# Transformer block with linear attention, squared-ReLU feed-forward and spike counts

A Trainium2 kernel in raw Bass, and a series of changes to it. Each change is traced through the code, then its result is given.

The kernel takes 16 groups of 512 tokens, two groups to a batch, through attention without a softmax, a squared-ReLU feed-forward layer and a residual that adds spike counts. Operands of the large products are split into a float32r high half (ACT) and a low half (DVE or Pool), and the tensor engine multiplies the halves into PSUM banks. Spike counts are found by comparing the feed-forward output with five precomputed thresholds. Five engine programs run in one block, each stepping over the groups with work for neighbouring groups interleaved, while the sync engine loads and stores. Buffers are reused by slot (four for `xs`, `x1` and `rstd1`, two for `qT`, a single `kv_scaled`), and counted semaphores order accesses, including many between instructions of one engine.

## The inputs

The reference program's inputs, by name, type and shape:

~~~text
L0_attn_x: float32 [8, 1024, 256]
L0_attn_wq: float32 [64, 256]
L0_attn_wk: float32 [64, 256]
L0_attn_wv: float32 [64, 256]
L0_attn_wo: float32 [256, 64]
L0_ffn_W_fc: float32 [1024, 256]
L0_ffn_W_proj: float32 [256, 1024]
~~~

## The kernel

This version passes the check below. Parts that the changes do not touch are left out, as marked.

~~~python
import concourse.bass as bass
from concourse import mybir
from contextlib import ExitStack
import math
import numpy as np
BATCHES, SEQ, EMB, HEAD, HID = 8, 1024, 256, 64, 1024
P = 128
GROUP = 512
TILES = GROUP // P
GROUPS = BATCHES * SEQ // GROUP
PER_BATCH = SEQ // GROUP
EC = EMB // P
FC = HID // P
GE = TILES * EMB
RING = 4
EPS = 1e-5
ATT_SCALE = math.sqrt(3.0 / HEAD)
BETA, THRESHOLD, NUM_STEPS = 0.9, 1.0, 5
UNROLL = 4
def spike_counts(y):
    y, one = np.float32(y), np.float32(1.0)
    mem, count = np.float32(0.0), 0
    for _ in range(NUM_STEPS):
        reset = one if mem > np.float32(THRESHOLD) else np.float32(0.0)
        mem = np.float32(np.float32(np.float32(BETA) * mem) + y) - reset * np.float32(THRESHOLD)
        count += int(mem > np.float32(THRESHOLD))
    return count
def spike_thresholds():
    found = []
    for n in range(1, NUM_STEPS + 1):
        low, high = (int(np.float32(v).view(np.int32)) for v in (0.01, 4.0))
        while high - low > 1:
            mid = (low + high) // 2
            if spike_counts(np.int32(mid).view(np.float32)) >= n:
                high = mid
            else:
                low = mid
        found.append(float(np.int32(low).view(np.float32)))
    return found
def build(nc, x, w_kv, w_qq, w_o, w_up, w_down, out):
    f32, f32r = mybir.dt.float32, mybir.dt.float32r
    ACT, ALU = mybir.ActivationFunctionType, mybir.AluOpType
    THETA = spike_thresholds()
# ... lines 44 to 46 left out
    with ExitStack() as ctx:
        def sb(name, shape, dt=f32):
            return ctx.enter_context(nc.sbuf_tensor(name, shape, dt))
        def bank(name):
            return ctx.enter_context(nc.psum_tensor(name, [P, 512], f32))
        def sem(name):
            return ctx.enter_context(nc.semaphore(name))
# ... lines 54 to 93 left out
        def by_matmul(r, n):
            return isinstance(r, int) and n < 3
        def turn_banks(n):
            return (work_ps, hid_ps, y_ps)[n]
        def x_turned(r, n, k):
            if by_matmul(r, n):
                return turn_banks(n)[k][:, :]
            return x2n[:, k * GROUP:(k + 1) * GROUP]
        def turn2_banks(r, n):
            return {0: y_ps}.get(n, work_ps) if isinstance(r, int) else work_ps
        def q_bank(r, n):
            return {0: work_ps[1], 2: y_ps[1]}.get(n, work_ps[0]) if isinstance(r, int) else work_ps[0]
        def kv_bank(r, n):
            return {1: y_ps[0]}.get(n, kv_ps) if isinstance(r, int) else kv_ps
# ... lines 108 to 128 left out
        kvT_done, kvT_ready = sem("kvT_done"), sem("kvT_ready")
        kv_turned, kv_in_scale, kv_high, kv_ready = sem("kv_turned"), sem("kv_in_scale"), sem("kv_high"), sem("kv_ready")
        q_done, q_high, q_rest, q_ready = sem("q_done"), sem("q_high"), sem("q_rest"), sem("q_ready")
        energy_done, energy_out, energy_ready = sem("energy_done"), sem("energy_out"), sem("energy_ready")
        eo_done, eo_high, eo_ready = sem("eo_done"), sem("eo_high"), sem("eo_ready")
# ... lines 134 to 139 left out
        def counted(r, first, per_round):
            assert first > 0 or isinstance(r, int), first
            return r * per_round + first
        def upto(r, n, per=1, plus=0):
            return counted(r, per * n + plus, per * UNROLL)
        def upto_batches(r, n):
            return counted(r, n // PER_BATCH, UNROLL // PER_BATCH)
        def upto_slot(r, n):
            return counted(r, 16 * (n // RING + 1), 16 * UNROLL // RING)
        BLOCK_LOADS = 16 * 4 * EC
        BY_MATMUL = 3
        def steps(eng, step):
            for i in range(GROUPS + 1):
                step(0, i)
        def there(r, n):
            return not isinstance(r, int) or 0 <= n < GROUPS
        def is_first(r, i):
            return isinstance(r, int) and i == 0
        def is_last(r, n):
            return isinstance(r, int) and n == GROUPS - 1
        def lane(r, n, which):
            return 1 if isinstance(r, int) and n == 1 else which
        def closes_batch(n):
            return n % PER_BATCH == PER_BATCH - 1
        block = ctx.enter_context(nc.Block())
        @block.sync
        def _(sp):
            def load(r, n):
                if there(r, n - RING):
                    sp.wait_ge(x1_ready, upto(r, n - RING + 1))
                sp.dma_start(xs[:, n % RING, :], x_d[r * UNROLL + n, :, :]).then_inc(x_loaded[n % RING], 16)
            def load_blocks(r, n):
                if not isinstance(r, int) or n > BY_MATMUL:
                    sp.wait_ge(x_turn, upto(r, n - BY_MATMUL))
                for i in range(4):
                    for k in range(EC):
                        dst = x_block[32 * i:32 * (i + 1), k * GROUP:(k + 1) * GROUP]
                        sp.dma_start(dst.rearrange("q (t b e) -> q t b e", t=TILES, b=4), x_blocks[r * UNROLL + n, i, k])\
                            .then_inc(x_block_loaded, 16)
            def store(r, n):
                sp.wait_ge(out_ready, upto(r, n + 1, 2))
                sp.dma_start(out_d[r * UNROLL + n, :, :], x1[:, n % RING, :]).then_inc(x1_free[n % RING], 16)
            def store_last(first, end):
                sp.wait_ge(last_step, end * (NUM_STEPS + 1))
                n, cols = GROUPS - 1, slice(first * EMB, end * EMB)
                sp.dma_start(out_d[n, :, cols], x1[:, n % RING, cols]).then_inc(x1_free[n % RING], 16)
            def step(r, i):
                if there(r, i + RING) and not (isinstance(r, int) and i < 0):
                    load_blocks(r, i + RING)
                if there(r, i + RING + 1):
                    load(r, i + RING + 1)
                if there(r, i - 1):
                    store(r, i - 1)
            sp.dma_start(wkv_raw[:, :], w_kv).then_inc(w_loaded["kv"], 16)
            for pair, loaded in enumerate((first_pair_loaded, x_loaded[0])):
                cols = slice(pair * GE // 2, (pair + 1) * GE // 2)
                sp.dma_start(xs[:, 0, cols], x_d[0, :, cols]).then_inc(loaded, 16)
            sp.dma_start(wqq_raw[:, :], w_qq).then_inc(w_loaded["qq"], 16)
            load(0, 1)
            sp.dma_start(wup_raw, w_up).then_inc(w_loaded["up"], 16)
            sp.dma_start(wdn_raw, w_down).then_inc(w_loaded["down"], 16)
            sp.dma_start(wo2[:, :], w_o).then_inc(w_loaded["o"], 16)
            load(0, 2)
            load(0, 3)
            load_blocks(0, 3)
            for i in range(-1, GROUPS):
                step(0, i)
            store_last(0, 2)
            store_last(2, 3)
            store_last(3, 4)
            for n, s in enumerate(x1_free):
                sp.wait_ge(s, 16 * (GROUPS // RING + 1 + 2 * (n == (GROUPS - 1) % RING)))
        @block.gpsimd
        def _(pool):
            nc.gpsimd.memset(ident[:, :], 0.0).then_inc(ident_zero, 1)
            nc.gpsimd.memset(averager[:, :], 1.0 / EMB).then_inc(averager_ready, 1)
            nc.gpsimd.memset(neg_half[:, :], -0.5).then_inc(half_ready, 1)
            pool.wait_ge(ident_zero, 1)
# ... lines 218 to 220 left out
            def inverse_deviation(r, n, which):
                pool.wait_ge(moments_ready[which], upto(r, n + 1))
                b = lane(r, n, which)
                power = rstd2[:, :] if which else rstd1[:, n % RING, :]
                nc.gpsimd.tensor_tensor(power, ve[b][:, :], neg_half[:, :], ALU.pow)\
                    .then_inc(rstd_ready[which], 1)
            def low_half_of_weights(out_high, raw, high, low, ready, h):
                pool.wait_ge(out_high, h + 1)
                chunks = slice(h * high.shape[1] // 2, (h + 1) * high.shape[1] // 2)
                nc.gpsimd.tensor_tensor(low[:, chunks, :], raw.rearrange("p (k n) -> p k n", k=low.shape[1])[:, chunks, :],
                                        high[:, chunks, :].bitcast(f32), ALU.subtract).then_inc(ready, 1)
            def x_low_half(r, n):
                for k in range(EC):
                    pool.wait_ge(xT_high, upto(r, n, EC, k + 1))
                    last = nc.gpsimd.tensor_tensor(xT_l[:, n % 2, k, :], x_turned(r, n, k),
                                                   xT_h[:, n % 2, k, :].bitcast(f32), ALU.subtract)
                last.then_inc(xT_ready, 1)
            def low_half(r, i, c):
                pool.wait_ge(hid_high, upto(r, i, FC, c + 1))
                nc.gpsimd.tensor_tensor(hid_l[:, i % 2, c, :], hid[:, c % 4, :], hid_h[:, i % 2, c, :].bitcast(f32),
                                        ALU.subtract).then_inc(hid_ready, 1)
            def step(r, i):
                for c in range(FC):
                    if c == (1 if is_first(r, i) else 4) and there(r, i + 3):
                        inverse_deviation(r, 2 if is_first(r, i) else i + 3, 0)
                    if c == 4 and there(r, i + 1):
                        inverse_deviation(r, i + 1, 1)
                    if c == 2 and there(r, i + 3) and not is_first(r, i):
                        x_low_half(r, i + 3)
                    if there(r, i):
                        low_half(r, i, c)
                if is_first(r, i):
                    inverse_deviation(r, 3, 0)
            inverse_deviation(0, 0, 0)
            inverse_deviation(0, 1, 0)
            low_half_of_weights(wup_high, wup_raw, wup_h, wup_l, wup_ready, 0)
# ... lines 257 to 259 left out
            inverse_deviation(0, 0, 1)
            steps(pool, step)
        @block.scalar
        def _(act):
            def high_half_of_weights(centred, raw, high, out_high):
                act.wait_ge(centred, 1)
                nc.scalar.activation(high[:, :, :], raw, ACT.Copy).then_inc(out_high, 1)
            def half_of_columns(loaded, raw, high, out_high, h):
                act.wait_ge(loaded, 16)
                chunks = slice(h * high.shape[1] // 2, (h + 1) * high.shape[1] // 2)
                nc.scalar.activation(high[:, chunks, :], raw.rearrange("p (k n) -> p k n", k=high.shape[1])[:, chunks, :],
                                     ACT.Copy).then_inc(out_high, 1)
            def rectify(r, i, c):
                act.wait_ge(up_done, upto(r, i, FC, c + 1))
                if there(r, i - 1) or c > 1:
                    act.wait_ge(hid_done, upto(r, i, FC, c - 1))
                nc.scalar.activation(relu[:, c % 2, :], hid_ps[c % 2][:, :], ACT.Relu).then_inc(relu_done, 1)
            def square(r, i, c):
                act.wait_ge(relu_done, upto(r, i, FC, c + 1))
                if there(r, i - 1) or c > 3:
                    act.wait_ge(hid_ready, upto(r, i, FC, c - 3))
                nc.scalar.activation(hid[:, c % 4, :], relu[:, c % 2, :], ACT.Square).then_inc(hid_done, 1)
            def high_half(r, i, c):
                act.wait_ge(hid_done, upto(r, i, FC, c + 1))
                nc.scalar.activation(hid_h[:, i % 2, c, :], hid[:, c % 4, :], ACT.Copy).then_inc(hid_high, 1)
            def kvT_out(r, n):
                act.wait_ge(kvT_done, upto(r, n + 1))
                if there(r, n - 1):
                    act.wait_ge(kv_turned, upto(r, n))
                nc.scalar.activation(kvT[:, :], kv_bank(r, n)[:, :], ACT.Copy).then_inc(kvT_ready, 1)
            def kv_high_half(r, n):
                act.wait_ge(kv_in_scale, upto(r, n + 1))
                if there(r, n - 1):
                    act.wait_ge(energy_done, upto(r, n))
                src = kv_scaled[:, :].rearrange("p (a d) -> p a d", d=HEAD)
                dst = kv[:, :, :, 0, :].rearrange("p t s d -> p (t s) d")
                nc.scalar.activation(dst, src, ACT.Copy).then_inc(kv_high, 1)
            def q_high_half(r, n):
                act.wait_ge(q_done, upto(r, n + 1))
                if there(r, n - 2):
                    act.wait_ge(att_done, upto(r, n - 1))
                nc.scalar.activation(qT[0:HEAD, n % 2, :], q_bank(r, n)[0:HEAD, :], ACT.Copy).then_inc(q_high, 1)
            def energy_first_half(r, n):
                act.wait_ge(energy_done, upto(r, n + 1))
                if there(r, n - PER_BATCH):
                    act.wait_ge(energy_ready, upto_batches(r, n - 1))
                nc.scalar.activation(energy_half[:, :], e_ps[:, 0:HEAD], ACT.Copy, scale=ATT_SCALE)\
                    .then_inc(energy_out, 1)
            def eo_high_half(r, n):
                act.wait_ge(eo_done, upto_batches(r, n + 1))
                if there(r, n - 2):
                    act.wait_ge(att_done, upto(r, n - 1))
                nc.scalar.activation(eo_h[:, :], e_ps[:, 0:EMB], ACT.Copy).then_inc(eo_high, 1)
            def xT_high_half(r, n):
                if by_matmul(r, n):
                    act.wait_ge(first_x_turn, n + 1)
                else:
                    act.wait_ge(x_turn, upto(r, n + 1 - BY_MATMUL))
                if there(r, n - 2):
                    act.wait_ge(q_done, upto(r, n - 1))
                for k in range(EC):
                    nc.scalar.activation(xT_h[:, n % 2, k, :], x_turned(r, n, k), ACT.Copy).then_inc(xT_high, 1)
            def x2T_high_half(r, n):
                act.wait_ge(x2n_turned, upto(r, n + 1))
                if there(r, n - 2):
                    act.wait_ge(up_done, upto(r, n - 1, FC))
                for k in range(EC):
                    nc.scalar.activation(x2T_h[:, n % 2, k, :], turn2_banks(r, n)[k][:, :], ACT.Copy).then_inc(x2T_high, 1)
            def first_step():
                for c in range(FC):
                    rectify(0, 0, c)
                    if c:
                        high_half(0, 0, c - 1)
                    square(0, 0, c)
                    if c == 0:
                        xT_high_half(0, 2)
                        xT_high_half(0, 3)
                    if c == 2:
                        kvT_out(0, 2)
                    if c == 3:
                        q_high_half(0, 2)
                    if c == 4:
                        kv_high_half(0, 2)
                    if c == 6:
                        kvT_out(0, 3)
                        x2T_high_half(0, 1)
                high_half(0, 0, FC - 1)
                kv_high_half(0, 3)
            def step(r, i):
                if is_first(r, i):
                    first_step()
                    return
                for c in range(FC):
                    if there(r, i):
                        rectify(r, i, c)
                        if c:
                            high_half(r, i, c - 1)
                        square(r, i, c)
                    if c == 0 and there(r, i + 2):
                        q_high_half(r, i + 2)
                    if there(r, i + 2) and closes_batch(i + 2):
                        if c == 1:
                            energy_first_half(r, i + 2)
                        if c == 2:
                            eo_high_half(r, i + 2)
                    if c == 1 and there(r, i + 3):
                        xT_high_half(r, i + 3)
                    if c == 6 and there(r, i + 3):
                        kvT_out(r, i + 3)
                    if c == 6 and there(r, i + 1):
                        x2T_high_half(r, i + 1)
                if there(r, i):
                    high_half(r, i, FC - 1)
                if there(r, i + 3):
                    kv_high_half(r, i + 3)
            high_half_of_weights(wkv_centred, wkv_raw[:, :], wkv_h, wkv_high)
            act.wait_ge(wq_centred, 1)
            nc.scalar.activation(wq_hl[:, :, 0, :], wqq_raw.rearrange("p (k s n) -> p k s n", k=EC, s=2)[:, :, 0, :], ACT.Copy).then_inc(wq_high, 1)
            xT_high_half(0, 0)
            xT_high_half(0, 1)
# ... lines 380 to 391 left out
            x2T_high_half(0, 0)
            steps(act, step)
        @block.vector
        def _(dve):
            def as_f32(half):
                return half.bitcast(f32)
            nc.vector.memset(credit[:, 0:1], 0.0).then_inc(y_free, 2)
            for n, s in enumerate(x1_free):
                nc.vector.memset(credit[:, 1 + n:2 + n], 0.0).then_inc(s, 16)
            def low_half_of_weights(out_high, raw, high, low, ready):
                dve.wait_ge(out_high, 1)
                nc.vector.tensor_tensor(low[:, :, :], raw.rearrange("p (k n) -> p k n", k=low.shape[1]),
                                        as_f32(high[:, :, :]), ALU.subtract).then_inc(ready, 1)
            def centre_weights(loaded, raw, first, centred):
                dve.wait_ge(loaded, 16)
                dve.wait_ge(mean_done, first + 1)
                w = raw.rearrange("p (k n) -> p k n", k=EC)
                mean = (y_ps[0], e_ps)[first][:, 0:2 * HEAD].unsqueeze(1).broadcast_to([P, EC, 2 * HEAD])
                nc.vector.tensor_tensor(w, w, mean, ALU.subtract).then_inc(centred, 1)
            def kv_scale(r, n):
                dve.wait_ge(kv_turned, upto(r, n + 1))
                dve.wait_ge(rstd_ready[0], upto(r, n + 1))
                if there(r, n - 1):
                    dve.wait_ge(kv_ready, upto(r, n))
                if not isinstance(r, int) or n >= 2:
                    dve.wait_ge(q_ready, 3 if isinstance(r, int) and n == 2 else upto(r, n))
                by_token = rstd1[:, n % RING, :].unsqueeze(2).broadcast_to([P, TILES, 2 * HEAD])
                nc.vector.tensor_tensor(kv_scaled[:, :].rearrange("p (t d) -> p t d", t=TILES),
                                        kv_bank(r, n)[:, :].rearrange("p (t d) -> p t d", t=TILES),
                                        by_token, ALU.mult).then_inc(kv_in_scale, 1)
            def kv_low_half(r, n):
                dve.wait_ge(kv_high, upto(r, n + 1))
                src = kv_scaled[:, :].rearrange("p (a d) -> p a d", d=HEAD)
                high = kv[:, :, :, 0, :].rearrange("p t s d -> p (t s) d")
                low = kv[:, :, :, 1, :].rearrange("p t s d -> p (t s) d")
                nc.vector.tensor_tensor(low, src, as_f32(high), ALU.subtract).then_inc(kv_ready, 1)
            def moments(r, n, which):
                b = lane(r, n, which)
                if there(r, n - 1) and b == which:
                    dve.wait_ge(rstd_ready[which], upto(r, n))
                    if which:
                        dve.wait_ge(x2n_ready, upto(r, n, 2))
                if isinstance(r, int) and which == 1 and n == 0:
                    dve.wait_ge(rstd_ready[0], 2)
                for t in range(TILES):
                    if t == TILES // 2 and isinstance(r, int) and n == 0 and which == 0:
                        dve.wait_ge(x_loaded[0], 16)
                    last = nc.vector.bn_stats(stat[b][:, t, :], (xs, x1)[which][:, n % RING, t * EMB:(t + 1) * EMB])
                last.then_inc(stats_done[which], 1)
                dve.wait_ge(stats_done[which], upto(r, n + 1))
                nc.vector.memset(credit[:, 1 + RING + which:2 + RING + which], 0.0)
                for t in range(TILES):
                    last = nc.vector.bn_aggr(mv[b][:, t, :], stat[b][:, t, :])
                last.then_inc(aggregated[which], 1)
                dve.wait_ge(aggregated[which], upto(r, n + 1))
                nc.vector.tensor_scalar(ve[b][:, :], mv[b][:, :, 1], EPS, None, ALU.add)\
                    .then_inc(moments_ready[which], 1)
# ... lines 449 to 460 left out
            def residual(r, n):
                dve.wait_ge(att_done, upto(r, n + 1))
                dve.wait_ge(x1_free[n % RING], upto_slot(r, n))
                for t in range(TILES):
                    cols = slice(t * EMB, (t + 1) * EMB)
                    att = work_ps[t // 2][:, (t % 2) * EMB:(t % 2 + 1) * EMB]
                    last = nc.vector.scalar_tensor_tensor(x1[:, n % RING, cols], att, rstd1[:, n % RING, t:t + 1],
                                                          xs[:, n % RING, cols], ALU.mult, ALU.add)
                last.then_inc(x1_ready, 1)
                dve.wait_ge(x1_ready, upto(r, n + 1))
            def xT_low_half(r, n):
                for k in range(EC):
                    dve.wait_ge(xT_high, upto(r, n, EC, k + 1))
                    last = nc.vector.tensor_tensor(xT_l[:, n % 2, k, :], x_turned(r, n, k),
                                                   as_f32(xT_h[:, n % 2, k, :]), ALU.subtract)
                last.then_inc(xT_ready, 1)
            def x2T_low_half(r, n):
                for k in range(EC):
                    dve.wait_ge(x2T_high, upto(r, n, EC, k + 1))
                    last = nc.vector.tensor_tensor(x2T_l[:, n % 2, k, :], turn2_banks(r, n)[k][:, :],
                                                   as_f32(x2T_h[:, n % 2, k, :]), ALU.subtract)
                last.then_inc(x2T_ready, 1)
            def turn_blocks(r, n):
                dve.wait_ge(x_block_loaded, counted(r, BLOCK_LOADS * (n - BY_MATMUL + 1), BLOCK_LOADS * UNROLL))
                dve.wait_ge(x2n_turned, upto(r, n - 2))
                nc.vector.transpose(x2n[:, :], x_block[:, :]).then_inc(x_turn, 1)
            def q_low_half(r, n):
                dve.wait_ge(q_high, upto(r, n + 1))
                dve.wait_ge(kv_ready, 2 if isinstance(r, int) and n < 3 else upto(r, n + 1))
                if there(r, n - 1):
                    dve.wait_ge(q_ready, upto(r, n))
                nc.vector.tensor_tensor(kv_scaled[HEAD:P, :], q_bank(r, n)[0:HEAD, :],
                                        as_f32(qT[0:HEAD, n % 2, :]), ALU.subtract).then_inc(q_rest, 1)
                dve.wait_ge(q_rest, upto(r, n + 1))
                nc.vector.tensor_tensor(qT[HEAD:P, n % 2, :], q_bank(r, n)[HEAD:P, :], kv_scaled[HEAD:P, :], ALU.add)\
                    .then_inc(q_ready, 1)
            def energy_sum(r, n):
                dve.wait_ge(energy_out, upto_batches(r, n + 1))
                if there(r, n - PER_BATCH):
                    dve.wait_ge(eo_done, upto_batches(r, n - 1))
                for twice in range(2):
                    last = nc.vector.scalar_tensor_tensor(energy[:, twice, :], e_ps[:, HEAD:P], ATT_SCALE,
                                                          energy_half[:, :], ALU.mult, ALU.add)
                last.then_inc(energy_ready, 1)
            def eo_low_half(r, n):
                dve.wait_ge(eo_high, upto_batches(r, n + 1))
                nc.vector.tensor_tensor(eo_l[:, :], e_ps[:, 0:EMB], as_f32(eo_h[:, :]), ALU.subtract)\
                    .then_inc(eo_ready, 1)
            PAIR_OPS = 2 * (NUM_STEPS + 1)
            COUNTED = PAIR_OPS - 2
            def spikes(r, n, pair, ops):
                for o in ops:
                    level, a = o // 2, o % 2
                    y = y_ps[pair][:, a * EMB:(a + 1) * EMB]
                    acc = cnt[:, pair, a, :]
                    cols = slice((2 * pair + a) * EMB, (2 * pair + a + 1) * EMB)
                    if o == 0:
                        dve.wait_ge(y_done, upto(r, n, 2, pair + 1))
                        if pair:
                            dve.wait_ge(out_ready, upto(r, n, 2, 1))
                    if 2 <= o < PAIR_OPS - 1:
                        dve.wait_ge(count_step, upto(r, n, 2 * COUNTED, pair * COUNTED + o - 1))
                    if o == PAIR_OPS - 1:
                        dve.wait_ge(y_free, upto(r, n, 2, pair + 3))
                    if level == 0:
                        nc.vector.tensor_scalar(acc, y, THETA[0], None, ALU.is_gt).then_inc(count_step, 1)
                    elif level < NUM_STEPS:
                        nc.vector.scalar_tensor_tensor(acc, y, THETA[level], acc, ALU.is_gt, ALU.add)\
                            .then_inc(y_free if o == PAIR_OPS - 3 else count_step, 1)
                    else:
                        nc.vector.scalar_tensor_tensor(x1[:, n % RING, cols], acc, 1.0 / NUM_STEPS,
                                                       x1[:, n % RING, cols], ALU.mult, ALU.add)\
                            .then_inc(out_ready if o == PAIR_OPS - 1 else count_step, 1)
            def last_spikes(t):
                cols = slice(t * EMB, (t + 1) * EMB)
                acc, mine = cnt[:, t // 2, t % 2, :], x1[:, (GROUPS - 1) % RING, cols]
                y = last_banks[t][:, 0:EMB]
                dve.wait_ge(last_y_done, t + 1)
                dve.wait_ge(out_ready, 2 * (GROUPS - 1))
                nc.vector.tensor_scalar(acc, y, THETA[0], None, ALU.is_gt).then_inc(last_step, 1)
                for level in range(1, NUM_STEPS):
                    dve.wait_ge(last_step, t * (NUM_STEPS + 1) + level)
# ... lines 543 to 545 left out
                nc.vector.scalar_tensor_tensor(mine, acc, 1.0 / NUM_STEPS, mine, ALU.mult, ALU.add)\
                    .then_inc(last_step, 1)
            def first_moments(r, n):
                if isinstance(r, int) and n == 0:
                    dve.wait_ge(first_pair_loaded, 16)
                else:
                    dve.wait_ge(x_loaded[n % RING], upto_slot(r, n))
                moments(r, n, 0)
            def first_step():
                turn_blocks(0, 3)
                xT_low_half(0, 2)
                first_moments(0, 2)
                xT_low_half(0, 3)
                residual(0, 1)
                moments(0, 1, 1)
                q_low_half(0, 2)
                kv_scale(0, 2)
                kv_low_half(0, 2)
                normalise(0, 1)
                x2T_low_half(0, 1)
                first_moments(0, 3)
                kv_scale(0, 3)
                kv_low_half(0, 3)
            def step(r, i):
                if is_first(r, i):
                    first_step()
                    return
                if there(r, i - 2):
                    spikes(r, i - 2, 1, range(0, PAIR_OPS // 2))
                if there(r, i + 3):
                    turn_blocks(r, i + 3)
                if there(r, i + 2):
                    q_low_half(r, i + 2)
                if there(r, i + 2) and closes_batch(i + 2):
                    energy_sum(r, i + 2)
                if there(r, i - 2):
                    spikes(r, i - 2, 1, range(PAIR_OPS // 2, PAIR_OPS))
                if there(r, i + 2) and closes_batch(i + 2):
                    eo_low_half(r, i + 2)
                if there(r, i + 3):
                    first_moments(r, i + 3)
                if there(r, i + 1):
                    residual(r, i + 1)
                    moments(r, i + 1, 1)
                if is_last(r, i - 1):
                    for t in range(TILES):
                        last_spikes(t)
                    return
                if there(r, i - 1):
                    spikes(r, i - 1, 0, range(0, PAIR_OPS // 2))
                if there(r, i + 1):
                    normalise(r, i + 1)
                if there(r, i - 1):
                    spikes(r, i - 1, 0, range(PAIR_OPS // 2, PAIR_OPS))
                if there(r, i + 1):
                    x2T_low_half(r, i + 1)
                if there(r, i + 3):
                    kv_scale(r, i + 3)
                    kv_low_half(r, i + 3)
            centre_weights(w_loaded["kv"], wkv_raw[:, :], 0, wkv_centred)
            centre_weights(w_loaded["qq"], wqq_raw[:, :], 1, wq_centred)
            first_moments(0, 0)
            low_half_of_weights(wkv_high, wkv_raw[:, :], wkv_h, wkv_l, wkv_ready)
            xT_low_half(0, 0)
            dve.wait_ge(wq_high, 1)
            nc.vector.tensor_tensor(wq_hl[:, :, 1, :], wqq_raw.rearrange("p (k s n) -> p k s n", k=EC, s=2)[:, :, 0, :], as_f32(wq_hl[:, :, 0, :]),
                                    ALU.subtract).then_inc(wq_ready, 1)
            xT_low_half(0, 1)
            first_moments(0, 1)
            kv_scale(0, 0)
            kv_low_half(0, 0)
            kv_scale(0, 1)
# ... lines 618 to 625 left out
            x2T_low_half(0, 0)
            steps(dve, step)
        @block.tensor
        def _(pe):
            mm = nc.tensor.matmul
            pe.wait_ge(ident_ready, 1)
            def three(dst, a, b, start, stop):
                mm(dst, a[0], b[0], start=start, stop=False)
                mm(dst, a[0], b[1], start=False, stop=False)
                return mm(dst, a[1], b[0], start=False, stop=stop)
            def keep_warm(rounds, idle=y_ps[1]):
                with pe.Fori(0, rounds) as _:
                    for _ in range(UNROLL):
                        nc.tensor.transpose(idle[:, 0:P], ident[:, :], ident[:, :])
            def turn_first(r, n):
                if n == 2:
                    pe.wait_ge(x2T_ready, 1)
                for t in range(TILES):
                    if n:
                        pe.wait_ge(x_loaded[n], 16)
                    elif t % 2 == 0:
                        pe.wait_ge((first_pair_loaded, x_loaded[0])[t // 2], 16)
                    for k in range(EC):
                        at = t * EMB + k * P
                        last = nc.tensor.transpose(turn_banks(n)[k][:, t * P:(t + 1) * P], xs[:, n, at:at + P], ident[:, :])
                last.then_inc(first_x_turn, 1)
            def average_weights(loaded, raw, first):
                pe.wait_ge(loaded, 16)
                for k in range(EC):
                    last = mm((y_ps[0], e_ps)[first][:, 0:2 * HEAD], averager[:, :], raw[:, k * 2 * HEAD:(k + 1) * 2 * HEAD],
                              start=(k == 0), stop=(k == EC - 1))
                last.then_inc(mean_done, 1)
            def turn_second(r, n):
                for t in range(TILES):
                    if t % 2 == 0:
                        pe.wait_ge(x2n_ready, upto(r, n, 2, t // 2 + 1))
                    for k in range(EC):
                        at = t * EMB + k * P
                        last = nc.tensor.transpose(turn2_banks(r, n)[k][:, t * P:(t + 1) * P], x2n[:, at:at + P],
                                                   ident[:, :])
                last.then_inc(x2n_turned, 1)
            def project_kv(r, n):
                pe.wait_ge(xT_ready, upto(r, n + 1))
                if there(r, n - 2):
                    pe.wait_ge(kv_ready, upto(r, n))
                if isinstance(r, int) and n == 0:
                    pe.wait_ge(wkv_ready, 1)
                for k in range(EC):
                    last = three(kv_bank(r, n)[:, :], (wkv_h[:, k, :], wkv_l[:, k, :]),
                                 (xT_h[:, n % 2, k, :], xT_l[:, n % 2, k, :]), k == 0, k == EC - 1)
                last.then_inc(kvT_done, 1)
            def turn_kv(r, n):
                pe.wait_ge(kvT_ready, upto(r, n + 1))
                for t in range(TILES):
                    cols = slice(t * P, (t + 1) * P)
                    last = nc.tensor.transpose(kv_bank(r, n)[:, cols], kvT[:, cols], ident[:, :])
                last.then_inc(kv_turned, 1)
            def project_q(r, n):
                if isinstance(r, int) and n < 3:
                    pe.wait_ge(xT_ready, n + 1)
                    pe.wait_ge(wq_ready, 1)
                else:
                    pe.wait_ge(x2T_ready, upto(r, n - 1))
                both = [wq_hl[:, k, :, :].rearrange("p s d -> p (s d)") for k in range(EC)]
                mm(q_bank(r, n)[:, :], both[0], xT_h[:, n % 2, 0, :], start=True, stop=False)
                for k in range(EC):
                    mm(q_bank(r, n)[0:HEAD, :], wq_hl[:, k, 0, :], xT_l[:, n % 2, k, :], start=False, stop=False)
                last = mm(q_bank(r, n)[:, :], both[1], xT_h[:, n % 2, 1, :], start=False, stop=True)
                last.then_inc(q_done, 1)
            def energy_sum(r, n):
                pe.wait_ge(kv_ready, upto(r, n + 1))
                if not closes_batch(n):
                    if there(r, n - PER_BATCH):
                        pe.wait_ge(eo_ready, upto_batches(r, n))
                for t in range(TILES):
                    flat = [kv[:, t, s, :, :].rearrange("p h d -> p (h d)") for s in range(2)]
                    last = mm(e_ps[:, 0:P], flat[1], flat[0], start=(t == 0 and not closes_batch(n)),
                              stop=(t == TILES - 1 and closes_batch(n)))
                last.then_inc(energy_done, 1)
            def energy_times_wo(r, n):
                pe.wait_ge(energy_ready, upto_batches(r, n + 1))
                if isinstance(r, int) and n == PER_BATCH - 1:
                    pe.wait_ge(w_loaded["o"], 16)
                mm(e_ps[:, 0:EMB], energy[:, :, :].rearrange("p t d -> p (t d)"), wo2[:, :],
                   start=True, stop=True).then_inc(eo_done, 1)
            def attend(r, n):
                pe.wait_ge(eo_ready, upto_batches(r, n + PER_BATCH))
                pe.wait_ge(q_ready, upto(r, n + 2 if there(r, n + 1) and not (isinstance(r, int) and n == 1) else n + 1))
                for t in range(TILES):
                    dst = work_ps[t // 2][:, (t % 2) * EMB:(t % 2 + 1) * EMB]
                    q = qT[:, n % 2, t * P:(t + 1) * P]
                    mm(dst, q, eo_h[:, :], start=True, stop=False)
                    last = mm(dst, q, eo_l[:, :], start=False, stop=True)
                last.then_inc(att_done, 1)
# ... lines 720 to 746 left out
            def last_project_down(t, halves):
                cols = slice(t * P, (t + 1) * P)
                for half in halves:
                    pe.wait_ge(hid_ready, (GROUPS - 1) * FC + (half + 1) * FC // 2)
                    for f in range(half * FC // 2, (half + 1) * FC // 2):
                        last = three(last_banks[t][:, 0:EMB], (hid_h[:, (GROUPS - 1) % 2, f, cols],
# ... lines 753 to 756 left out
            def first_step():
                for c in range(FC):
                    project_up(0, 0, c)
                    if c == 0:
                        turn_first(0, 2)
                    if c == 1:
                        attend(0, 1)
                    if c == 2:
                        project_kv(0, 2)
                    if c == 3:
                        project_q(0, 2)
                    if c == 4:
                        turn_kv(0, 2)
                    if c == 6:
                        energy_sum(0, 2)
                        project_kv(0, 3)
                        turn_second(0, 1)
                    if c == 7:
                        turn_kv(0, 3)
            def step(r, i):
                if is_first(r, i):
                    first_step()
                    return
                if is_last(r, i - 1):
                    last_project_down(0, [0])
                    last_project_down(1, [0])
                    last_project_down(0, [1])
                    last_project_down(1, [1])
                    last_project_down(2, [0, 1])
                    last_project_down(3, [0, 1])
                    return
                for c in range(FC):
                    if there(r, i):
                        project_up(r, i, c)
                    if there(r, i - 1):
                        project_down(r, i - 1, c)
                    if c == 0 and there(r, i + 2):
                        project_q(r, i + 2)
                    if c == 1 and there(r, i + 2):
                        energy_sum(r, i + 2)
                    if c == 2 and there(r, i + 2) and closes_batch(i + 2):
                        energy_times_wo(r, i + 2)
                    if c == 3 and there(r, i + 1):
                        attend(r, i + 1)
                    if c == 6 and there(r, i + 3):
                        project_kv(r, i + 3)
                    if c == 6 and there(r, i + 1):
                        turn_second(r, i + 1)
                    if c == 7 and there(r, i + 3):
                        turn_kv(r, i + 3)
            keep_warm(4)
            pe.wait_ge(averager_ready, 1)
            average_weights(w_loaded["kv"], wkv_raw, 0)
            average_weights(w_loaded["qq"], wqq_raw, 1)
            turn_first(0, 0)
            turn_first(0, 1)
            keep_warm(3)
            project_kv(0, 0)
            project_q(0, 0)
            turn_kv(0, 0)
            project_kv(0, 1)
            project_q(0, 1)
            turn_kv(0, 1)
            energy_sum(0, 0)
            energy_sum(0, 1)
            keep_warm(2)
            energy_times_wo(0, PER_BATCH - 1)
            keep_warm(2)
            attend(0, 0)
            keep_warm(12)
            turn_second(0, 0)
            keep_warm(4, work_ps[1])
            steps(pe, step)
def kernel(L0_attn_x, L0_attn_wq, L0_attn_wk, L0_attn_wv, L0_attn_wo, L0_ffn_W_fc, L0_ffn_W_proj):
    import concourse.bacc as bacc
    from concourse.bass_utils import run_bass_kernel_spmd
    def chunks(w):
        rows, n = w.shape
        return np.ascontiguousarray(w.reshape(rows // P, P, n).transpose(1, 0, 2).reshape(P, -1))
    x, wq, wk, wv, wo, w_fc, w_proj = (np.asarray(a) for a in (
        L0_attn_x, L0_attn_wq, L0_attn_wk, L0_attn_wv, L0_attn_wo, L0_ffn_W_fc, L0_ffn_W_proj))
    arrays = {
# ... lines 839 to 846 left out
    args = [nc.dram_tensor(f"{n}_dram", a.shape, mybir.dt.float32, kind="ExternalInput").ap()
            for n, a in arrays.items()]
    out = nc.dram_tensor("out_dram", (BATCHES * SEQ, EMB), mybir.dt.float32, kind="ExternalOutput").ap()
# ... lines 850 to 853 left out
~~~

## The check

Each version is built for the chip and then run in the instruction-level simulator with its race detector on. The run must end, and the outputs must be finite and agree with the reference within bounds. A version can fail by a data race (a PSUM bank conflict among them), a semaphore race, a deadlock, NaN or inf, wrong values, a read of memory that it has not written, or a refusal by the build. The simulator fills memory that was never written with NaN and refuses most reads of bytes that still belong to an earlier tile.

## Change 1, to the kernel above

~~~diff
--- before.py
+++ after.py
@@ -241,7 +241,7 @@
                                         ALU.subtract).then_inc(hid_ready, 1)
             def step(r, i):
                 for c in range(FC):
-                    if c == (1 if is_first(r, i) else 4) and there(r, i + 3):
+                    if c == 1 and there(r, i + 3):
                         inverse_deviation(r, 2 if is_first(r, i) else i + 3, 0)
                     if c == 4 and there(r, i + 1):
                         inverse_deviation(r, i + 1, 1)
@@ -298,7 +298,7 @@
                 act.wait_ge(q_done, upto(r, n + 1))
                 if there(r, n - 2):
                     act.wait_ge(att_done, upto(r, n - 1))
-                nc.scalar.activation(qT[0:HEAD, n % 2, :], q_bank(r, n)[0:HEAD, :], ACT.Copy).then_inc(q_high, 1)
+                nc.scalar.activation(qT[:, n % 2, :], q_bank(r, n)[:, :], ACT.Copy).then_inc(q_high, 1)
             def energy_first_half(r, n):
                 act.wait_ge(energy_done, upto(r, n + 1))
                 if there(r, n - PER_BATCH):
@@ -570,20 +570,16 @@
                 if is_first(r, i):
                     first_step()
                     return
-                if there(r, i - 2):
-                    spikes(r, i - 2, 1, range(0, PAIR_OPS // 2))
                 if there(r, i + 3):
                     turn_blocks(r, i + 3)
                 if there(r, i + 2):
                     q_low_half(r, i + 2)
                 if there(r, i + 2) and closes_batch(i + 2):
                     energy_sum(r, i + 2)
-                if there(r, i - 2):
-                    spikes(r, i - 2, 1, range(PAIR_OPS // 2, PAIR_OPS))
+                if there(r, i + 3):
+                    first_moments(r, i + 3)
                 if there(r, i + 2) and closes_batch(i + 2):
                     eo_low_half(r, i + 2)
-                if there(r, i + 3):
-                    first_moments(r, i + 3)
                 if there(r, i + 1):
                     residual(r, i + 1)
                     moments(r, i + 1, 1)
@@ -602,6 +598,8 @@
                 if there(r, i + 3):
                     kv_scale(r, i + 3)
                     kv_low_half(r, i + 3)
+                if there(r, i - 1):
+                    spikes(r, i - 1, 1, range(PAIR_OPS))
             centre_weights(w_loaded["kv"], wkv_raw[:, :], 0, wkv_centred)
             centre_weights(w_loaded["qq"], wqq_raw[:, :], 1, wq_centred)
             first_moments(0, 0)
~~~

The change runs Pool's `inverse_deviation` for group `i + 3` at `c == 1`, makes `q_high_half` copy all partitions of a `qT` slot, puts `first_moments` before `eo_low_half`, and moves all pair-1 `spikes` to the end of the previous step. Two things are to be checked: whether `moments_ready[0]` can arrive while Pool holds back `hid_ready` at `c == 1`, and whether the moved `spikes` keep the order `count_step`, `y_free` and `out_ready` expect.

At `c == 1` of step i Pool has run one `low_half`, so `hid_ready` stands at 8i + 1. `square` asks for 8i + c - 3, so ACT passes every `c` up to 4. Pool wants `moments_ready[0]` at i + 4, from `first_moments(r, i + 3)`. Above that call DVE needs `q_high` (ACT, `c == 0`), `energy_out` (ACT, `c == 1`) and `x2n_turned` at i + 1 from the previous step. The call itself adds `x_loaded` and `rstd_ready[0]` at i + 3, given one step earlier. None needs another `hid_ready`, so the wait ends.

Of a pair's 12 ops ten raise `count_step`, op 9 raises `y_free` and op 11 `out_ready`. The sequence is still pair 0, pair 1, next group. Pair p of group n therefore starts at 20n + 10p, 2n + p + 2 and 2n + p, which fits waits of 20n + 10p + o - 1, 2n + p + 3 and, for pair 1, 2n + 1.

The `energy_ready`, `eo_ready` and `x2n_ready` that PE needs in step i are signalled above the moved call. Step 15 finishes group 14, giving the 30 that `last_spikes` asks of `out_ready`. The wider `qT` copy follows `att_done` n - 1, and `q_low_half` overwrites its upper rows after `q_high` n + 1.

Verdict: it passes the check.

Result: the version passed the check.

## Change 2, on top of change 1

~~~diff
--- before.py
+++ after.py
@@ -17,6 +17,9 @@
 ATT_SCALE = math.sqrt(3.0 / HEAD)
 BETA, THRESHOLD, NUM_STEPS = 0.9, 1.0, 5
 UNROLL = 4
+FIRST = 1
+LOOPS = (GROUPS - 3 - FIRST) // UNROLL
+LAST = FIRST + UNROLL * LOOPS
 def spike_counts(y):
     y, one = np.float32(y), np.float32(1.0)
     mem, count = np.float32(0.0), 0
@@ -149,7 +152,12 @@
         BLOCK_LOADS = 16 * 4 * EC
         BY_MATMUL = 3
         def steps(eng, step):
-            for i in range(GROUPS + 1):
+            for i in range(0, FIRST):
+                step(0, i)
+            with eng.Fori(0, LOOPS) as r:
+                for j in range(UNROLL):
+                    step(r, FIRST + j)
+            for i in range(LAST, GROUPS + 1):
                 step(0, i)
         def there(r, n):
             return not isinstance(r, int) or 0 <= n < GROUPS
@@ -202,7 +210,13 @@
             load(0, 2)
             load(0, 3)
             load_blocks(0, 3)
-            for i in range(-1, GROUPS):
+            for i in range(-1, FIRST):
+                step(0, i)
+            loops = (GROUPS - RING - 1 - FIRST) // UNROLL
+            with sp.Fori(0, loops) as r:
+                for j in range(UNROLL):
+                    step(r, FIRST + j)
+            for i in range(FIRST + UNROLL * loops, GROUPS):
                 step(0, i)
             store_last(0, 2)
             store_last(2, 3)
@@ -241,7 +255,7 @@
                                         ALU.subtract).then_inc(hid_ready, 1)
             def step(r, i):
                 for c in range(FC):
-                    if c == 1 and there(r, i + 3):
+                    if c == (1 if is_first(r, i) else 3) and there(r, i + 3):
                         inverse_deviation(r, 2 if is_first(r, i) else i + 3, 0)
                     if c == 4 and there(r, i + 1):
                         inverse_deviation(r, i + 1, 1)
@@ -298,7 +312,7 @@
                 act.wait_ge(q_done, upto(r, n + 1))
                 if there(r, n - 2):
                     act.wait_ge(att_done, upto(r, n - 1))
-                nc.scalar.activation(qT[:, n % 2, :], q_bank(r, n)[:, :], ACT.Copy).then_inc(q_high, 1)
+                nc.scalar.activation(qT[0:HEAD, n % 2, :], q_bank(r, n)[0:HEAD, :], ACT.Copy).then_inc(q_high, 1)
             def energy_first_half(r, n):
                 act.wait_ge(energy_done, upto(r, n + 1))
                 if there(r, n - PER_BATCH):
@@ -487,8 +501,6 @@
             def q_low_half(r, n):
                 dve.wait_ge(q_high, upto(r, n + 1))
                 dve.wait_ge(kv_ready, 2 if isinstance(r, int) and n < 3 else upto(r, n + 1))
-                if there(r, n - 1):
-                    dve.wait_ge(q_ready, upto(r, n))
                 nc.vector.tensor_tensor(kv_scaled[HEAD:P, :], q_bank(r, n)[0:HEAD, :],
                                         as_f32(qT[0:HEAD, n % 2, :]), ALU.subtract).then_inc(q_rest, 1)
                 dve.wait_ge(q_rest, upto(r, n + 1))
~~~

The change rolls the steps into `Fori` loops, moves Pool's later `inverse_deviation` to `c == 3`, narrows the `q_high_half` copy to `qT[0:HEAD]`, and drops the `q_ready` wait from `q_low_half`. Two things are to be checked: whether every rewrite of `kv_scaled[HEAD:P]` in `q_low_half` is ordered after the previous call's read, and whether the looped semaphore thresholds equal the unrolled ones.

In `q_low_half` the subtraction writes `kv_scaled[HEAD:P, :]`; the addition reads it and raises `q_ready`. For group 1 the subtraction waits for `q_high` 2 and `kv_ready` 2. ACT raises `q_high` to 2 after `q_done` 2, since its `att_done` wait begins at n = 2. `kv_ready` 2 was already required by group 0's call. Neither count follows from group 0's addition. `attend(0, 0)` asks `q_ready` for 2 and `kv_scale(0, 2)` for 3, both only reached after group 1's own addition. Group 1's write is therefore unordered against group 0's read of the same half of `kv_scaled`: a data race.

The detector's rule is what breaks. By the Trainium skill's "VectorE: DVE Perf Modes", the subtraction, whose output starts in another quadrant than that of DVE's `energy_sum` just before it, is held until earlier Vector instructions finish, so by that page's model a chip's data survives.

The loops themselves hold. `upto(r, n)` gives 4r + n per unit, steps 1 to 12 run in three rounds of four (on the sync engine steps 1 to 8 in two), and slots modulo 2 and 4 repeat every round.

Verdict: it fails with a data race.

Result: the version failed with a data race.

~~~text
RaceCondition: Single-core race (core 0)
WRITE(kv_scaled) without proper synchronization with prior op READ(kv_scaled) which is DVE instruction #39, but this WRITE is only synchronized with DVE instructions through #38.
Prior Instruction I-1516 : DVE TensorTensor wait:S[q_rest]>=1 out=[dt.float32r@qT_set+65536:[[1024, 64], [1, 512]]] in=[dt.float32@work_ps1_set+32768:[[512, 64], [1, 512]], dt.float32@kv_scaled_set+32768:[[512, 64], [1, 512]]] op=AluOpType.add  update:S[q_ready]++1
Current Instruction I-1522 : DVE TensorTensor wait:S[kv_ready]>=2 out=[dt.float32@kv_scaled_set+32768:[[512, 64], [1, 512]]] in=[dt.float32@work_ps0_set:[[512, 64], [1, 512]], dt.float32@qT_set+512:[[1024, 64], [1, 512]]] op=AluOpType.subtract  update:S[q_rest]++1
~~~

## Change 3, on top of change 1

~~~diff
--- before.py
+++ after.py
@@ -17,6 +17,9 @@
 ATT_SCALE = math.sqrt(3.0 / HEAD)
 BETA, THRESHOLD, NUM_STEPS = 0.9, 1.0, 5
 UNROLL = 4
+FIRST = 1
+LOOPS = (GROUPS - 3 - FIRST) // UNROLL
+LAST = FIRST + UNROLL * LOOPS
 def spike_counts(y):
     y, one = np.float32(y), np.float32(1.0)
     mem, count = np.float32(0.0), 0
@@ -149,7 +152,12 @@
         BLOCK_LOADS = 16 * 4 * EC
         BY_MATMUL = 3
         def steps(eng, step):
-            for i in range(GROUPS + 1):
+            for i in range(0, FIRST):
+                step(0, i)
+            with eng.Fori(0, LOOPS) as r:
+                for j in range(UNROLL):
+                    step(r, FIRST + j)
+            for i in range(LAST, GROUPS + 1):
                 step(0, i)
         def there(r, n):
             return not isinstance(r, int) or 0 <= n < GROUPS
@@ -202,7 +210,13 @@
             load(0, 2)
             load(0, 3)
             load_blocks(0, 3)
-            for i in range(-1, GROUPS):
+            for i in range(-1, FIRST):
+                step(0, i)
+            loops = (GROUPS - RING - 1 - FIRST) // UNROLL
+            with sp.Fori(0, loops) as r:
+                for j in range(UNROLL):
+                    step(r, FIRST + j)
+            for i in range(FIRST + UNROLL * loops, GROUPS):
                 step(0, i)
             store_last(0, 2)
             store_last(2, 3)
@@ -241,7 +255,7 @@
                                         ALU.subtract).then_inc(hid_ready, 1)
             def step(r, i):
                 for c in range(FC):
-                    if c == 1 and there(r, i + 3):
+                    if c == (1 if is_first(r, i) else 3) and there(r, i + 3):
                         inverse_deviation(r, 2 if is_first(r, i) else i + 3, 0)
                     if c == 4 and there(r, i + 1):
                         inverse_deviation(r, i + 1, 1)
@@ -298,7 +312,7 @@
                 act.wait_ge(q_done, upto(r, n + 1))
                 if there(r, n - 2):
                     act.wait_ge(att_done, upto(r, n - 1))
-                nc.scalar.activation(qT[:, n % 2, :], q_bank(r, n)[:, :], ACT.Copy).then_inc(q_high, 1)
+                nc.scalar.activation(qT[0:HEAD, n % 2, :], q_bank(r, n)[0:HEAD, :], ACT.Copy).then_inc(q_high, 1)
             def energy_first_half(r, n):
                 act.wait_ge(energy_done, upto(r, n + 1))
                 if there(r, n - PER_BATCH):
@@ -413,8 +427,8 @@
                 dve.wait_ge(rstd_ready[0], upto(r, n + 1))
                 if there(r, n - 1):
                     dve.wait_ge(kv_ready, upto(r, n))
-                if not isinstance(r, int) or n >= 2:
-                    dve.wait_ge(q_ready, 3 if isinstance(r, int) and n == 2 else upto(r, n))
+                    if not isinstance(r, int) or n > 2:
+                        dve.wait_ge(q_ready, upto(r, n))
                 by_token = rstd1[:, n % RING, :].unsqueeze(2).broadcast_to([P, TILES, 2 * HEAD])
                 nc.vector.tensor_tensor(kv_scaled[:, :].rearrange("p (t d) -> p t d", t=TILES),
                                         kv_bank(r, n)[:, :].rearrange("p (t d) -> p t d", t=TILES),
~~~

The change rolls the steps into `Fori` loops, moves Pool's later `inverse_deviation` to `c == 3`, narrows the `q_high_half` copy, and limits `kv_scale`'s `q_ready` wait to looped groups and `n > 2`. Two things are to be checked: whether the looped thresholds and buffer slots match the unrolled ones, and whether `kv_scale(0, 2)` writes `kv_scaled` only after `q_low_half(0, 2)` has finished reading it.

`LOOPS` is (16 - 3 - 1) // 4 = 3, so the loop covers steps 1 to 12 and the tail 13 to 16. `upto` yields per * (4r + n) + plus, `upto_batches` 2r + n // 2 and `upto_slot` 16 * (r + n // 4 + 1), the unrolled numbers. Slots `n % RING` and `n % 2` repeat every four groups. The loops hold.

`first_step` on DVE runs `q_low_half(0, 2)` and then `kv_scale(0, 2)`. The former ends with an addition that reads `kv_scaled[HEAD:P, :]` and raises `q_ready` to 3. The latter writes all of `kv_scaled` after `kv_turned` 3, `rstd_ready[0]` 3 and `kv_ready` 2. `kv_turned` comes from `turn_kv(0, 2)`, which waits only for `kvT_ready`; the deviation follows `first_moments(0, 2)`, issued earlier; `kv_ready` 2 came from `kv_low_half(0, 1)`. With n = 2 outside `n > 2`, no wait covers the addition, and the write races with its read.

On a chip, by a model of the hardware, the multiplication would be held until the addition ends, because its PSUM start quadrant differs (the Trainium skill, "VectorE: DVE Perf Modes"). The detector still requires a semaphore.

Verdict: it fails with a data race.

Result: the version failed with a data race.

~~~text
RaceCondition: Single-core race (core 0)
WRITE(kv_scaled) without proper synchronization with prior op READ(kv_scaled) which is DVE instruction #95, but this WRITE is only synchronized with DVE instructions through #94.
Prior Instruction I-1608 : DVE TensorTensor wait:S[q_rest]>=3 out=[dt.float32r@qT_set+65536:[[1024, 64], [1, 512]]] in=[dt.float32@y_ps1_set+32768:[[512, 64], [1, 512]], dt.float32@kv_scaled_set+32768:[[512, 64], [1, 512]]] op=AluOpType.add  update:S[q_ready]++1
Current Instruction I-1612 : DVE TensorTensor wait:S[kv_ready]>=2 out=[dt.float32@kv_scaled_set:[[512, 128], [1, 512]]] in=[dt.float32@kv_ps_set:[[512, 128], [1, 512]], dt.float32@rstd1_set+8:[[16, 128], [1, 4], [0, 128]]] op=AluOpType.mult  update:S[kv_in_scale]++1
~~~

## Change 4, on top of change 1

~~~diff
--- before.py
+++ after.py
@@ -241,7 +241,7 @@
                                         ALU.subtract).then_inc(hid_ready, 1)
             def step(r, i):
                 for c in range(FC):
-                    if c == 1 and there(r, i + 3):
+                    if c == (1 if is_first(r, i) else 3) and there(r, i + 3):
                         inverse_deviation(r, 2 if is_first(r, i) else i + 3, 0)
                     if c == 4 and there(r, i + 1):
                         inverse_deviation(r, i + 1, 1)
@@ -298,7 +298,7 @@
                 act.wait_ge(q_done, upto(r, n + 1))
                 if there(r, n - 2):
                     act.wait_ge(att_done, upto(r, n - 1))
-                nc.scalar.activation(qT[:, n % 2, :], q_bank(r, n)[:, :], ACT.Copy).then_inc(q_high, 1)
+                nc.scalar.activation(qT[0:HEAD, n % 2, :], q_bank(r, n)[0:HEAD, :], ACT.Copy).then_inc(q_high, 1)
             def energy_first_half(r, n):
                 act.wait_ge(energy_done, upto(r, n + 1))
                 if there(r, n - PER_BATCH):
~~~

The change moves Pool's `inverse_deviation` for group `i + 3` from `c == 1` to `c == 3` in steps after the first, and narrows the `q_high_half` copy to `qT[0:HEAD]`. Two things are to be checked: whether `moments_ready[0]` can arrive while Pool holds back `hid_ready` at `c == 3`, and whether `qT[HEAD:P]` is fully written by `q_low_half` before `attend` reads it.

At `c == 3` of a later step i, Pool has finished three `low_half` calls, so `hid_ready` is 8i + 3. `square` wants 8i + c - 3, which lets ACT through `c` = 6. The awaited count, `moments_ready[0]` at i + 4, comes from `first_moments(r, i + 3)`. DVE gets there after `turn_blocks`, `q_low_half` and, when a batch closes, `energy_sum`; their inputs from ACT are `q_high` at `c == 0` and `energy_out` at `c == 1`. `rstd_ready[0]` at i + 3 dates from the previous step. Pool's own `x_low_half` at `c == 2` needs `xT_high`, which ACT gives at `c == 1`. The wait is met with `hid_ready` unmoved.

The addition in `q_low_half` writes `qT[HEAD:P, n % 2, :]`, all 64 upper partitions and 512 columns, then raises `q_ready` to n + 1. It reads `q_bank` and `kv_scaled`, while of `qT` the subtraction reads only `qT[0:HEAD]`, so nothing reads upper rows copied by ACT.

`attend` waits for `q_ready` of at least n + 1. Reuse is ordered too: `q_high_half` waits for `att_done` n - 1, and `q_low_half` for its `q_high`.

Verdict: it passes the check.

Result: the version passed the check.

## Change 5, on top of change 4

~~~diff
--- before.py
+++ after.py
@@ -17,6 +17,9 @@
 ATT_SCALE = math.sqrt(3.0 / HEAD)
 BETA, THRESHOLD, NUM_STEPS = 0.9, 1.0, 5
 UNROLL = 4
+FIRST = 1
+LOOPS = (GROUPS - 3 - FIRST) // UNROLL
+LAST = FIRST + UNROLL * LOOPS
 def spike_counts(y):
     y, one = np.float32(y), np.float32(1.0)
     mem, count = np.float32(0.0), 0
@@ -149,7 +152,12 @@
         BLOCK_LOADS = 16 * 4 * EC
         BY_MATMUL = 3
         def steps(eng, step):
-            for i in range(GROUPS + 1):
+            for i in range(0, FIRST):
+                step(0, i)
+            with eng.Fori(0, LOOPS) as r:
+                for j in range(UNROLL):
+                    step(r, FIRST + j)
+            for i in range(LAST, GROUPS + 1):
                 step(0, i)
         def there(r, n):
             return not isinstance(r, int) or 0 <= n < GROUPS
@@ -202,7 +210,13 @@
             load(0, 2)
             load(0, 3)
             load_blocks(0, 3)
-            for i in range(-1, GROUPS):
+            for i in range(-1, FIRST):
+                step(0, i)
+            loops = (GROUPS - RING - 1 - FIRST) // UNROLL
+            with sp.Fori(0, loops) as r:
+                for j in range(UNROLL):
+                    step(r, FIRST + j)
+            for i in range(FIRST + UNROLL * loops, GROUPS):
                 step(0, i)
             store_last(0, 2)
             store_last(2, 3)
@@ -486,14 +500,8 @@
                 nc.vector.transpose(x2n[:, :], x_block[:, :]).then_inc(x_turn, 1)
             def q_low_half(r, n):
                 dve.wait_ge(q_high, upto(r, n + 1))
-                dve.wait_ge(kv_ready, 2 if isinstance(r, int) and n < 3 else upto(r, n + 1))
-                if there(r, n - 1):
-                    dve.wait_ge(q_ready, upto(r, n))
-                nc.vector.tensor_tensor(kv_scaled[HEAD:P, :], q_bank(r, n)[0:HEAD, :],
-                                        as_f32(qT[0:HEAD, n % 2, :]), ALU.subtract).then_inc(q_rest, 1)
-                dve.wait_ge(q_rest, upto(r, n + 1))
-                nc.vector.tensor_tensor(qT[HEAD:P, n % 2, :], q_bank(r, n)[HEAD:P, :], kv_scaled[HEAD:P, :], ALU.add)\
-                    .then_inc(q_ready, 1)
+                nc.vector.tensor_tensor(qT[HEAD:P, n % 2, :], q_bank(r, n)[HEAD:P, :],
+                                        as_f32(qT[HEAD:P, n % 2, :]), ALU.subtract).then_inc(q_ready, 1)
             def energy_sum(r, n):
                 dve.wait_ge(energy_out, upto_batches(r, n + 1))
                 if there(r, n - PER_BATCH):
~~~

The change rolls the steps into `Fori` loops and reduces `q_low_half` to one subtraction of `qT[HEAD:P]` from `q_bank[HEAD:P]`, without `kv_scaled`, `q_rest` or the `kv_ready` and `q_ready` waits. Two things are to be checked: whether the looped semaphore thresholds equal the unrolled ones, and whether `qT[HEAD:P, n % 2, :]` already holds the operand that the subtraction needs when `q_low_half` reads it.

The loop runs steps 1 to 12 in three rounds of four, and `upto` gives per * (4r + n) + plus, the number that the unrolled step uses. Batch counts move by 2 a round and slots repeat every four groups. The thresholds hold.

`qT` has two printed writers. In the version it starts from, `q_high_half` writes `qT[0:HEAD, n % 2, :]`, partitions 0 to 63. Partitions 64 to 127 are written only by `q_low_half`, and that single instruction now also takes `qT[HEAD:P, n % 2, :]` as its second input. The wait for `q_high` n + 1 covers ACT's lower rows and nothing above them. On the first use of a slot the subtraction therefore reads 64 partitions that no instruction has written, so the check stops there.

A second fault lies behind it. The low half must be `q_bank[0:HEAD]` minus its rounded copy, plus `q_bank[HEAD:P]`; the new line uses the lower bank rows nowhere. The unwritten read is met first, since it happens before any output exists to compare.

Verdict: it reads memory that it has not written, or goes out of bounds.

Result: the version read memory that it had not written, or went out of bounds.

~~~text
RuntimeError: Attempt to read data for sbuf tensor qT (id: 25) accessed memory that's uninitialized
~~~

## Change 6, to the kernel above

~~~diff
--- before.py
+++ after.py
@@ -810,7 +810,7 @@
             average_weights(w_loaded["qq"], wqq_raw, 1)
             turn_first(0, 0)
             turn_first(0, 1)
-            keep_warm(3)
+            keep_warm(8)
             project_kv(0, 0)
             project_q(0, 0)
             turn_kv(0, 0)
@@ -819,11 +819,11 @@
             turn_kv(0, 1)
             energy_sum(0, 0)
             energy_sum(0, 1)
-            keep_warm(2)
+            keep_warm(4)
             energy_times_wo(0, PER_BATCH - 1)
             keep_warm(2)
             attend(0, 0)
-            keep_warm(12)
+            keep_warm(16)
             turn_second(0, 0)
             keep_warm(4, work_ps[1])
             steps(pe, step)
~~~

The change raises the round counts of three `keep_warm` calls in the tensor engine's prologue, from 3 to 8, 2 to 4 and 12 to 16. Two things are to be checked: whether `y_ps[1][:, 0:P]` holds nothing still needed by any engine while the added transposes write it, and whether no semaphore count or wait in the prologue depends on the number of rounds.

The three calls use the default `idle=y_ps[1]` and write its columns 0 to 127. Around them PE uses other banks: `turn_first` for groups 0 and 1 fills `work_ps` and `hid_ps`, `average_weights` uses `y_ps[0]` and `e_ps`, `kv_bank` gives `kv_ps` and `y_ps[0]`, `q_bank` gives `work_ps[1]` and `work_ps[0]`, and `attend(0, 0)` writes `work_ps`. The first useful data in `y_ps[1]` comes from `turn_second(0, 0)`, after the last of these calls, and covers all 512 columns. Its readers, `x2T_high_half(0, 0)` and then `x2T_low_half(0, 0)`, start from `x2n_turned`. The Trainium skill's "TensorE: Matmul & The Clock Gate" says that matmuls complete in program order, so no added transpose lands on that data.

The transposes rise from 12, 8 and 48 to 32, 16 and 64. None carries `then_inc`, the `Fori` body holds no wait, and the round index is unused. Their only input, `ident`, is covered by `pe.wait_ge(ident_ready, 1)` at the top of the block. Every count in the prologue is therefore the same for any number of rounds.

Verdict: it passes the check.

Result: the version passed the check.

## Change 7, to the kernel above

~~~diff
--- before.py
+++ after.py
@@ -241,7 +241,7 @@
                                         ALU.subtract).then_inc(hid_ready, 1)
             def step(r, i):
                 for c in range(FC):
-                    if c == (1 if is_first(r, i) else 4) and there(r, i + 3):
+                    if c == 1 and there(r, i + 3):
                         inverse_deviation(r, 2 if is_first(r, i) else i + 3, 0)
                     if c == 4 and there(r, i + 1):
                         inverse_deviation(r, i + 1, 1)
@@ -298,7 +298,7 @@
                 act.wait_ge(q_done, upto(r, n + 1))
                 if there(r, n - 2):
                     act.wait_ge(att_done, upto(r, n - 1))
-                nc.scalar.activation(qT[0:HEAD, n % 2, :], q_bank(r, n)[0:HEAD, :], ACT.Copy).then_inc(q_high, 1)
+                nc.scalar.activation(qT[:, n % 2, :], q_bank(r, n)[:, :], ACT.Copy).then_inc(q_high, 1)
             def energy_first_half(r, n):
                 act.wait_ge(energy_done, upto(r, n + 1))
                 if there(r, n - PER_BATCH):
~~~

The change runs Pool's `inverse_deviation` for group `i + 3` at `c == 1` in the steps after the first, and makes `q_high_half` copy all partitions of `q_bank` into `qT`. Two things are to be checked: whether the vector engine can reach `first_moments`, past `eo_low_half`, while Pool holds back `hid_ready` at `c == 1`, and whether the copy into `qT[HEAD:P]` is ordered against `attend` and `q_low_half`.

During the wait at `c == 1` of a later step, `hid_ready` is 8i + 1. ACT's `square` needs 8i + c - 3, so ACT runs through `c` = 4. DVE stands before `first_moments(r, i + 3)` until `eo_low_half` passes. Its chain is `energy_done` (PE, `c == 1`), `energy_first_half` (ACT, `c == 1`), DVE's `energy_sum`, `energy_times_wo` (PE, `c == 2`) and `eo_high_half` (ACT, `c == 2`). `square` at `c == 2` asks for 8i - 1, already there. The pair-1 `spikes` above concern group i - 2, whose `project_down` calls PE issued in step i - 1. `q_high` comes at ACT's `c == 0`, and `x2n_turned` at i + 1 and `rstd_ready[0]` at i + 3 come from the previous step. DVE reaches `first_moments`, and `moments_ready[0]` arrives.

The wider copy writes `qT[HEAD:P, n % 2, :]` after `att_done` n - 1, thus after `attend(r, n - 2)` read that slot; that `attend` had itself waited for `q_ready`, so the older addition is finished too. Its source is whole, since `project_q` writes `q_bank(r, n)[:, :]` before `q_done`.

`q_low_half` waits for `q_high` n + 1, and its addition overwrites the upper rows. `attend` reads them only after `q_ready` of at least n + 1.

Verdict: it passes the check.

Result: the version passed the check.

## Change 8, on top of change 1

~~~diff
--- before.py
+++ after.py
@@ -17,6 +17,9 @@
 ATT_SCALE = math.sqrt(3.0 / HEAD)
 BETA, THRESHOLD, NUM_STEPS = 0.9, 1.0, 5
 UNROLL = 4
+FIRST = 1
+LOOPS = (GROUPS - 3 - FIRST) // UNROLL
+LAST = FIRST + UNROLL * LOOPS
 def spike_counts(y):
     y, one = np.float32(y), np.float32(1.0)
     mem, count = np.float32(0.0), 0
@@ -149,7 +152,12 @@
         BLOCK_LOADS = 16 * 4 * EC
         BY_MATMUL = 3
         def steps(eng, step):
-            for i in range(GROUPS + 1):
+            for i in range(0, FIRST):
+                step(0, i)
+            with eng.Fori(0, LOOPS) as r:
+                for j in range(UNROLL):
+                    step(r, FIRST + j)
+            for i in range(LAST, GROUPS + 1):
                 step(0, i)
         def there(r, n):
             return not isinstance(r, int) or 0 <= n < GROUPS
@@ -202,7 +210,13 @@
             load(0, 2)
             load(0, 3)
             load_blocks(0, 3)
-            for i in range(-1, GROUPS):
+            for i in range(-1, FIRST):
+                step(0, i)
+            loops = (GROUPS - RING - 1 - FIRST) // UNROLL
+            with sp.Fori(0, loops) as r:
+                for j in range(UNROLL):
+                    step(r, FIRST + j)
+            for i in range(FIRST + UNROLL * loops, GROUPS):
                 step(0, i)
             store_last(0, 2)
             store_last(2, 3)
~~~

The change replaces the fully unrolled steps with a peeled first step, a `Fori` loop of four steps per round and an unrolled tail, with a separate loop for the sync engine. Two things are to be checked: whether every `upto`, `upto_batches` and `upto_slot` threshold in the loop equals its unrolled value, and whether all special cases that need an integer `r` fall outside the loop.

`FIRST` is 1 and `LOOPS` 3, so the loop runs steps 4r + 1 to 4r + 4, together 1 to 12, and the tail 13 to 16. `counted` returns `r * per_round + first`. With `per * UNROLL` a round, `upto` is per * (4r + n) + plus. `upto_batches` adds 2 a round, equal to (4r + n) // 2, and `upto_slot` adds 16, equal to 16 * ((4r + n) // 4 + 1). Slots modulo 4 and 2 repeat every four groups, and DRAM rows use `r * UNROLL + n`. The sync engine's two rounds cover steps 1 to 8, the rest being 9 to 15.

`is_first` concerns step 0, which is peeled, and `is_last` group 15, reached in the tail. Special banks and counts belong to n = 0, 1 or 2; `load_blocks` also skips its wait at n = 3, but in the loop it sees 5 or more. In the loop `q_bank` and `project_q` see n of 3 or more, `kv_bank` and `x_turned` 4 or more, `turn2_banks`, `attend` and `lane` 2 or more.

`there` is always true for a loop index. The unrolled test agrees, since i + 3 is at most 15, i - 1 at least 0, and the sync engine's i + 5 at most 13.

Verdict: it passes the check.

Result: the version passed the check.
